# A change to a kernel

A Trainium2 kernel in raw Bass. Each change is traced through the code before it is run; then its result is given, and at the end why.

## The inputs

From the reference program:

~~~python
kernel_name = 'mk_macaron_d1_jaxref_r8_382a0a'
~~~

The reference program's inputs, by name, type and shape:

~~~text
L0_attn_x: float32 [1, 1024, 256]
L0_attn_Wq: float32 [256, 256]
L0_attn_Wk: float32 [256, 64]
L0_attn_Wv: float32 [256, 64]
L0_attn_Wo: float32 [256, 256]
L0_attn_bo: float32 [256]
L0_ffn_router_weight: float32 [8, 256]
L0_ffn_e_score_correction_bias: float32 [8]
L0_ffn_gate_w: float32 [8, 176, 256]
L0_ffn_up_w: float32 [8, 176, 256]
L0_ffn_down_w: float32 [8, 256, 176]
L0_ffn_shared_gate_w: float32 [352, 256]
L0_ffn_shared_up_w: float32 [352, 256]
L0_ffn_shared_down_w: float32 [256, 352]
~~~

## The kernel

This version passes the check below. Parts that the changes do not touch are left out, as marked.

~~~python
from contextlib import ExitStack
import concourse.bass as bass
from concourse import mybir
F32 = mybir.dt.float32
F32R = mybir.dt.float32r
BF16 = mybir.dt.bfloat16
I32 = mybir.dt.int32
ALU = mybir.AluOpType
ACT = mybir.ActivationFunctionType
AX_X = mybir.AxisListType.X
P = 128
T = 1024
TT = T // P
H = 256
HC = H // P
E = 8
NG = 4
I_MOE = 176
I_SHARED = 352
SH_BLOCKS = -(-I_SHARED // P)
RT_BLOCKS = E * I_MOE // P
BLOCKS = SH_BLOCKS + RT_BLOCKS
HALF = 512
STEPS = 2 * BLOCKS
WARM = 18
LAST = BLOCKS - 2
GU = 4 * P
WB = GU + H
SCALE = 2.5
EPS = 1e-5
HEADS = 16
KV = 4
QG = HEADS // KV
D = 16
UNITS = TT * KV
QK_SCALE = 0.25
NEG = -1e30
GR = 2 * D
C_WQ = 0
C_WK = C_WQ + HC * QG * P
C_WV = C_WK + HC * P
C_WO = C_WV + HC * KV * D
C_RW = C_WO + QG * H
C_END = C_RW + HC * E
def macaron_kernel(nc, x_in, w_blocks, w_small, row_kind, router_bias, out_bias, out):
    with ExitStack() as ctx:
        def sb(name, shape, dt=F32, stack=ctx):
            return stack.enter_context(nc.sbuf_tensor(name, shape, dt))
        def sem(name):
            return ctx.enter_context(nc.semaphore(name))
        psum = ctx.enter_context(nc.psum_tensor("psum", [P, 8, 512], F32))
        bank = [psum[:, i, :] for i in range(8)]
        x = sb("x", [P, TT, H])
        xh = sb("xh", [P, HC, T], F32R)
        xl = sb("xl", [P, HC, T], F32R)
# ... lines 56 to 61 left out
        ident = sb("ident", [P, P])
# ... lines 63 to 71 left out
        mv = sb("mv", [P, TT, 2])
        ve = sb("ve", [P, TT])
        lnv = sb("lnv", [P, TT])
        rs = sb("rs", [P, TT])
# ... lines 76 to 83 left out
            cwb = sb("cwb", [P, RT_BLOCKS + 1, T], F32, ffn_stack)
# ... lines 85 to 108 left out
            rexp = sb("rexp", [P, QG, KV, GR], F32, attn_stack)
            rden = sb("rden", [P, QG * P], F32, attn_stack)
            att = sb("att", [P, QG * P], F32, attn_stack)
            oh = sb("oh", [P, QG * P], F32R, attn_stack)
            ol = sb("ol", [P, QG * P], F32R, attn_stack)
        wsm = cwb[:, RT_BLOCKS - 2:RT_BLOCKS + 1, :].rearrange("p a b -> p (a b)")
        xn = act_h[:, :, :].rearrange("p a (b n) -> p (a b) n", n=H)
        cw_dram = nc.dram_tensor("cw_dram", (TT * E, P), F32, kind="Internal").ap()
        s_x = [sem(f"s_x{k}") for k in range(2)]
# ... lines 118 to 128 left out
        s_ve = sem("s_ve")
        s_ln = sem("s_ln")
        s_rs = sem("s_rs")
        s_xn = sem("s_xn")
        s_xt = sem("s_xt")
        s_xh = sem("s_xh")
        s_xl = sem("s_xl")
# ... lines 136 to 143 left out
        s_ones = sem("s_ones")
# ... lines 145 to 177 left out
        s_pal = [sem(f"s_pal{k}") for k in range(2)]
# ... lines 179 to 183 left out
        s_vr = [sem(f"s_vr{k}") for k in range(2)]
# ... lines 185 to 188 left out
        s_rden = sem("s_rden")
        s_att = sem("s_att")
        s_oh = sem("s_oh")
        s_ol = sem("s_ol")
        s_wo = sem("s_wo")
        s_x2 = sem("s_x2")
        s_out = sem("s_out")
        PAIRS = TT // 2
        block = ctx.enter_context(nc.Block())
        def small_part(k):
            return slice(k * C_RW // 3, (k + 1) * C_RW // 3)
        def block_cols(b, a, z):
# ... lines 201 to 215 left out
        N_CWB = [sum(len(expert_runs(b)) for b in range(RT_BLOCKS) if stage_of(b) == k) for k in range(3)]
# ... lines 217 to 287 left out
        def _(pool):
# ... lines 289 to 307 left out
            def low_gate_up(b, r, n):
                pool.wait_ge(s_guh, n)
                pool.tensor_tensor(wl[:, r, 0:GU], block_cols(b, 0, GU), wh[:, r, 0:GU].bitcast(F32),
                                   ALU.subtract).then_inc(s_gul, 1)
            def low_down(b, r, n):
                pool.wait_ge(s_dwh, n)
                pool.tensor_tensor(wl[:, r, GU:WB], block_cols(b, GU, WB), wh[:, r, GU:WB].bitcast(F32),
                                   ALU.subtract).then_inc(s_dwl, 1)
            def first_low_parts(f):
                for b in range(2):
                    low_gate_up(b, b, BLOCKS * f + b + 1)
                    low_down(b, b, BLOCKS * f + b + 1)
            def low_parts(f):
                n = BLOCKS * f + 1
                low_gate_up(2, 0, n + 2)
                with pool.Fori(1, LAST // 2) as j:
                    for k in range(2):
                        low_gate_up(2 * j + k + 1, 1 - k, n + 2 * j + k + 1)
                        low_down(2 * j + k, k, n + 2 * j + k)
                low_gate_up(LAST + 1, 1, n + LAST + 1)
                low_down(LAST, 0, n + LAST)
                low_down(LAST + 1, 1, n + LAST + 1)
# ... lines 330 to 356 left out
            def own_tile(j, k, first=False):
                u, s = 8 * j + k, k % 2
                if not (first and k < 2):
                    pool.wait_ge(s_av, u - 1)
                for w, there in ((0, s_pah[1]), (1, s_pal[1])):
                    pool.wait_ge(there, u + 1)
                    pool.tensor_tensor(idle_p[:, 2 * s + w:2 * s + w + 1], kinds[:, 0:1], kinds[:, 1:2], ALU.add)
                    pool.affine_select(out=pcur[:, s, w, :].rearrange("p (h q) -> p h q", h=QG),
                                       in_=pall[:, s, w, :].rearrange("p (h q) -> p h q", h=QG),
                                       compare_op=ALU.is_ge, fill=0.0, base=0,
                                       pattern=[[0, QG], [1, P]], channel_multiplier=-1).then_inc(s_pm, 1)
            def heads_low(i):
                pool.wait_ge(s_oh, i + 1)
                if not (isinstance(i, int) and i == 0):
                    pool.wait_ge(s_wo, i)
                pool.tensor_tensor(ol[:], att[:], oh[:].bitcast(F32), ALU.subtract).then_inc(s_ol, 1)
            def unit_pair(j, first=False):
                for k in range(8):
                    own_tile(j, k, first)
                    if k == 5:
                        heads_low(2 * j)
                    if k == 1 and not first:
                        heads_low(2 * j - 1)
            unit_pair(0, True)
            with pool.Fori(1, TT // 2) as j:
                unit_pair(j)
            heads_low(TT - 1)
            first_low_parts(1)
            low_parts(1)
        @block.scalar
        def _(act):
            def inv_std(p, h):
                ts = slice(h * TT // 2, (h + 1) * TT // 2)
                act.wait_ge(s_ve, 2 * p + h + 1)
                act.activation(lnv[:, ts], ve[:, ts], ACT.Ln).then_inc(s_ln, 1)
                act.wait_ge(s_ln, 4 * p + 2 * h + 1)
                act.activation(rs[:, ts], lnv[:, ts], ACT.Exp, scale=-0.5).then_inc(s_ln, 1)
            def highs(p, h):
                for b in (2 * h, 2 * h + 1):
                    act.wait_ge(s_xt, PAIRS * p + b + 1)
                    act.activation(xh[:, :, 2 * P * b:2 * P * (b + 1)],
                                   bank[b].rearrange("p (c n) -> p c n", c=HC), ACT.Copy).then_inc(s_xh, 1)
            def high_gate_up(b, r, last):
                if last is not None:
                    act.wait_ge(s_u, last + 1)
                act.activation(wh[:, r, 0:GU], block_cols(b, 0, GU), ACT.Copy).then_inc(s_guh, 1)
            def high_down(b, r, last):
                if last is not None:
                    act.wait_ge(s_down, last + 1)
                act.activation(wh[:, r, GU:WB], block_cols(b, GU, WB), ACT.Copy).then_inc(s_dwh, 1)
            def half_step(f, j, k, first=False, last=False):
                s = STEPS * f + 4 * j + k
                act.wait_ge(s_g, s + 1)
                if not first:
                    act.wait_ge(s_hl, s - 3)
                act.activation(act_h[:, k, :], bank[4 + 2 * (k % 2)], ACT.Silu).then_inc(s_silu, 1)
                if first:
                    if k == 3:
                        high_gate_up(2, 0, s - 1)
                elif last:
                    if k == 0:
                        high_gate_up(LAST + 1, 1, s - 1)
                elif k % 2 == 0:
                    high_gate_up(2 * j + k // 2 + 1, (k // 2 + 1) % 2, s - 1)
                if last and k == 3 and f == 0:
                    act.preload_act_table_set("natural_log_exp_and_others")
                act.wait_ge(s_h, s + 1)
                if not first:
                    act.wait_ge(s_down, s - 3)
                act.activation(hh[:, k, :], act_h[:, k, :], ACT.Copy).then_inc(s_hh, 1)
                if last:
                    if k < 2:
                        high_down(LAST + k, k, s - 2)
                elif k % 2 == 0 and not first:
                    high_down(2 * j + k // 2, k // 2, s - 2)
            def first_blocks(f, b):
                if f == 0:
                    act.wait_ge(s_w[b], 16)
                high_gate_up(b, b, STEPS * f - 2 + b if f else None)
                high_down(b, b, STEPS * f - 2 + b if f else None)
            def ffn(f):
                def split_small(k):
                    if f == 0:
                        act.activation(ah[:, small_part(k)], wsm[:, small_part(k)], ACT.Copy).then_inc(s_ah, 1)
                half_step(f, 0, 0, first=True)
                if f == 0:
                    act.wait_ge(s_small, 16)
                split_small(0)
                half_step(f, 0, 1, first=True)
                split_small(1)
                act.wait_ge(s_logit, f + 1)
                act.activation(r8[:, 0, :], r8[:, 1, :], ACT.Exp, scale=-1.0).then_inc(s_er, 1)
                half_step(f, 0, 2, first=True)
                split_small(2)
                if f == 0:
                    act.wait_ge(s_w[2], 16 * 4)
                half_step(f, 0, 3, first=True)
                half_step(f, 1, 0)
                act.wait_ge(s_cwt, f + 1)
                act.activation(cwt[:], bank[7][0:TT * E, 0:P], ACT.Copy).then_inc(s_cwc, 1)
                for k in range(1, 4):
                    half_step(f, 1, k)
                with act.Fori(2, LAST // 2) as j:
                    for k in range(4):
                        half_step(f, j, k)
                for k in range(4):
                    half_step(f, LAST // 2, k, last=True)
            act.preload_act_table_set("natural_log_exp_and_others")
            for h in range(2):
                inv_std(0, h)
                first_blocks(0, h)
                highs(0, h)
            act.wait_ge(s_router, 16)
            act.activation(rw[:, :, 0, :], wsm[:, C_RW:C_END].rearrange("p (c e) -> p c e", c=HC), ACT.Copy).then_inc(s_rh, 1)
            ffn(0)
            inv_std(1, 0)
            for h in range(2):
                a, z = h * TT // 2, (h + 1) * TT // 2
                if h == 0:
                    highs(1, 0)
                    inv_std(1, 1)
                act.wait_ge(s_kp, h + 1)
                act.activation(kh[:, HALF * h:HALF * (h + 1)], bank[4], ACT.Copy).then_inc(s_kh, 1)
                for g in range(QG):
                    n = QG * h + g
                    act.wait_ge(s_qp, n + 1)
                    if n >= 2:
                        act.wait_ge(s_qs, n - 1)
                    act.activation(qh[:, n % 2, :], bank[5 + g % 2], ACT.Copy, scale=QK_SCALE).then_inc(s_qh, 1)
                    if g % 2 == 0:
                        act.activation(qb[:, 0, :], bank[5], ACT.Copy, scale=kinds[:, 0:1]).then_inc(s_qb, 1)
                    if n == 1:
                        highs(1, 1)
                    if g == 1:
                        act.wait_ge(s_v, h + 1)
                        act.activation(vc[:, a + 1:z + 1, :, 0:D], vf[:, a + 1:z + 1, :, :], ACT.Copy).then_inc(s_vch, 1)
                    if g == 2:
                        act.wait_ge(s_vd, h + 1)
                        act.activation(vdc[:, a:z, :, 0:D], vd[:, a:z], ACT.Copy).then_inc(s_vch, 1)
            for b in range(2):
                first_blocks(1, b)
            def unit(j, k, first=False):
                u = 8 * j + k
                s = k % 2
                if not (first and k == 0):
                    probs_high(u - 1, 1 - s, first and k < 3)
                if not (first and k < 2):
                    act.wait_ge(s_pt[1], u - 1)
                if k % 4 == 0 and not first:
                    act.wait_ge(s_rexp, 2 * j + k // 4 - 1)
                for h in range(QG):
                    lo = (h % 2) * 2 * P
                    if h % 2 == 0:
                        act.wait_ge(s_nm, 2 * u + h // 2 + 1)
                    i = act.activation(prob[:, s, h * P:(h + 1) * P], bank[2 * s + h // 2][:, lo:lo + P],
                                       ACT.Exp, bias=nmax[:, s, h:h + 1], accum_out=psums[:, k // 4, k % 4, h:h + 1])
                    if h % 2:
                        i.then_inc(s_exp[h // 2], 1)
                if k in (1, 5) and not (first and k == 1):
                    inverse_sums(2 * j + (-1 if k == 1 else 0))
                if k in (2, 6) and not (first and k == 2):
                    heads_high(2 * j + (-1 if k == 2 else 0))
            def probs_high(u, s, first):
                for b in range(2):
                    act.wait_ge(s_pt[b], u + 1)
                    if not first and b == 0:
                        act.wait_ge(s_av, u - 1)
                    act.activation(pall[:, s, 0, 2 * P * b:2 * P * (b + 1)], bank[4 + 3 * b][:, 0:2 * P], ACT.Copy)\
                       .then_inc(s_pah[b], 1)
            def inverse_sums(i):
                act.wait_ge(s_rt, i + 1)
                if not (isinstance(i, int) and i == 0):
                    act.wait_ge(s_att, i)
                act.activation(rden[:], bank[5], ACT.Copy).then_inc(s_rden, 1)
            def heads_high(i):
                act.wait_ge(s_att, i + 1)
                if not (isinstance(i, int) and i == 0):
                    act.wait_ge(s_wo, i)
                act.activation(oh[:], att[:], ACT.Copy).then_inc(s_oh, 1)
            for k in range(8):
                unit(0, k, True)
            with act.Fori(1, TT // 2) as j:
                for k in range(8):
                    unit(j, k)
            probs_high(UNITS - 1, 1, False)
            inverse_sums(TT - 1)
            heads_high(TT - 1)
            for h in range(2):
                inv_std(2, h)
                highs(2, h)
            ffn(1)
        @block.tensor
        def _(pe):
            def prep(p, h):
                if p == 0:
                    pe.wait_ge(s_pool, 6)
                for b in (2 * h, 2 * h + 1):
                    pe.wait_ge(s_xn, PAIRS * p + b + 1)
                    for c in range(HC):
                        for t in range(2):
                            at = (2 * c + t) * P
                            i = pe.transpose(bank[b][:, at:at + P], xn[:, 2 * b + t, c * P:(c + 1) * P], ident[:])
                    i.then_inc(s_xt, 1)
            def product(dst, left, right, n_left=None, first=True):
                pairs = [(0, 0), (0, 1), (1, 0)]
                chunks = len(left[0])
                for c in range(chunks):
                    for n, (a, b) in enumerate(pairs):
                        i = pe.matmul(dst, left[a][c], right[b][c], start=first and c == 0 and n == 0,
                                      stop=c == chunks - 1 and n == 2, skip_group_check=not first)
                return i
            def cols(w, at, n):
                return [w[:, at + c * n:at + (c + 1) * n] for c in range(HC)]
            def gate_up(f, j, k, t, r, first=False):
                s = STEPS * f + 4 * j + k
                if first:
                    pe.wait_ge(s_xl, PAIRS * 2 * f + 2 * t + 2)
                pe.wait_ge(s_gul, BLOCKS * f + 2 * j + r + 1)
                if not (first and k < 2):
                    pe.wait_ge(s_h, s - 1)
                for n, sm in ((0, s_g), (1, s_u)):
                    left = [[w[:, r, (2 * n + c) * P:(2 * n + c + 1) * P] for c in range(HC)] for w in (wh, wl)]
                    right = [[v[:, c, HALF * t:HALF * (t + 1)] for c in range(HC)] for v in (xh, xl)]
                    product(bank[4 + 2 * (k % 2) + n], left, right).then_inc(sm, 1)
# ... lines 581 to 598 left out
                                      rw[:, c, :, :].rearrange("p a e -> p (a e)"), start=n == 0, stop=n == 2 * HC - 1)
                i.then_inc(s_lp, 1)
            def ffn(f):
                gate_up(f, 0, 0, 0, 0, True)
                prep(2 * f, 1)
                gate_up(f, 0, 1, 0, 1, True)
                if f == 0:
                    pe.wait_ge(s_rl, 1)
                pe.wait_ge(s_xl, PAIRS * (2 * f + 1))
                logits()
                open_sums((0, 1))
                down(f, 0, 0, 0, 0)
                gate_up(f, 0, 2, 1, 0, True)
                down(f, 0, 1, 0, 1)
                gate_up(f, 0, 3, 1, 1, True)
                pe.wait_ge(s_logit, f + 1)
                open_sums((2, 3))
                gate_up(f, 1, 0, 0, 0)
                down(f, 0, 2, 1, 0)
                pe.wait_ge(s_h, STEPS * f + 4)
                pe.wait_ge(s_cw, f + 1)
                pe.transpose(bank[7][0:TT * E, 0:P], r8[:, 6, :], ident[:]).then_inc(s_cwt, 1)
                pe.wait_ge(s_cwc, f + 1)
                gate_up(f, 1, 1, 1, 0)
                down(f, 0, 3, 1, 1)
                def rest_of_pair(j):
                    gate_up(f, j, 2, 0, 1)
                    down(f, j, 0, 0, 0)
                    gate_up(f, j, 3, 1, 1)
                    down(f, j, 1, 1, 0)
                with pe.Fori(1, LAST // 2 - 1) as j:
                    rest_of_pair(j)
                    gate_up(f, j + 1, 0, 0, 0)
                    down(f, j, 2, 0, 1)
                    gate_up(f, j + 1, 1, 1, 0)
                    down(f, j, 3, 1, 1)
                z = LAST // 2
                rest_of_pair(z - 1)
                gate_up(f, z, 0, 0, 0)
                down(f, z - 1, 2, 0, 1)
                gate_up(f, z, 1, 0, 1)
                down(f, z - 1, 3, 1, 1)
                gate_up(f, z, 2, 1, 0)
                down(f, z, 0, 0, 0)
                down(f, z, 1, 0, 1)
                gate_up(f, z, 3, 1, 1)
                down(f, z, 2, 1, 0)
                down(f, z, 3, 1, 1)
# ... lines 647 to 649 left out
            for n in range(WARM):
                pe.matmul(bank[7], zeros[:, 0:P], zeros[:], start=True, stop=True)
            prep(0, 0)
            ffn(0)
            prep(1, 0)
            for h in range(2):
                pe.wait_ge(s_xl, PAIRS + 2 * h + 2)
                if h:
                    pe.wait_ge(s_kl, h)
                product(bank[4], parts(C_WK, P), xs(HALF * h, HALF * (h + 1))).then_inc(s_kp, 1)
                if h:
                    pe.wait_ge(s_v, h)
# ... lines 662 to 691 left out
            def turn(u, s, first=False):
                for b in range(2):
                    pe.wait_ge(s_exp[b], u + 1)
                    if not first:
                        pe.wait_ge(s_pal[b], u)
                    for h in range(2):
                        at = (2 * b + h) * P
                        i = pe.transpose(bank[4 + 3 * b][:, h * P:(h + 1) * P], prob[:, s, at:at + P], ident[:])
                    i.then_inc(s_pt[b], 1)
            def values(j, g, s, r, first=False):
                i = 2 * j + r
                pe.wait_ge(s_pal[1], 4 * i + g + 1)
                if g == 0:
                    pe.wait_ge(s_vr[r], 32 * (j + 1))
                    if not first:
                        pe.wait_ge(s_att, i)
                cs = slice(g * P, (g + 1) * P)
                for w in range(2):
                    o = g == 0 and w == 0
                    pe.matmul(bank[6], vprev[:, r, cs], pall[:, s, w, :], start=o, stop=False, skip_group_check=True)
                for w in range(2):
                    pe.wait_ge(s_pm, 8 * i + 2 * g + w + 1)
                    m = pe.matmul(bank[6], vdiff[:, r, cs], pcur[:, s, w, :], start=False, stop=g == KV - 1 and w == 1, skip_group_check=True)
                m.then_inc(s_av, 1)
            def turn_sums(i):
                pe.wait_ge(s_rexp, i + 1)
                if not (isinstance(i, int) and i == 0):
                    pe.wait_ge(s_x2, i)
                for h in range(QG):
                    m = pe.transpose(bank[5][:, h * P:(h + 1) * P], rexp[:, h, :, :].rearrange("p g r -> p (g r)"), ident[:])
                m.then_inc(s_rt, 1)
            def project(i):
                pe.wait_ge(s_ol, i + 1)
                left = [[v[:, h * P:(h + 1) * P] for h in range(QG)] for v in (oh, ol)]
                right = [[w[:, C_WO + h * H:C_WO + (h + 1) * H] for h in range(QG)] for w in (ah, al)]
                product(bank[5][:, 0:H], left, right).then_inc(s_wo, 1)
            def step(j, k, first=False):
                scores(j, k, first)
                if not (first and k == 0):
                    turn(8 * j + k - 1, (k + 1) % 2, first and k == 1)
                if k in (5, 1) and not (first and k == 1):
                    turn_sums(2 * j + (0 if k == 5 else -1))
                if not (first and k < 2):
                    values(j + (k - 2) // 8, (k - 2) % 4, k % 2, ((k - 2) // 4) % 2, first and k < 6)
                if k in (0, 4) and not (first):
                    project(2 * j + (-1 if k == 4 else -2))
            for k in range(8):
                if k == 1:
                    pe.wait_ge(s_kl, 2)
                    pe.wait_ge(s_qs, 2 * QG)
                step(0, k, True)
            with pe.Fori(1, TT // 2) as j:
                for k in range(8):
                    step(j, k)
            turn(UNITS - 1, 1)
            values(TT // 2 - 1, 2, 0, 1)
            project(TT - 2)
            turn_sums(TT - 1)
            values(TT // 2 - 1, 3, 1, 1)
            project(TT - 1)
            prep(2, 0)
            ffn(1)
        @block.vector
        def _(dve):
            links = [0]
            def link(i):
                links[0] += 1
                i.then_inc(s_dve, 1)
                dve.wait_ge(s_dve, links[0])
            def bn(h):
                for t in range(h * TT // 2, (h + 1) * TT // 2):
                    i = dve.bn_stats(bst[:, t, :], x[:, t, :])
                link(i)
            def variance(h):
                tiles = range(h * TT // 2, (h + 1) * TT // 2)
                ts = slice(tiles[0], tiles[-1] + 1)
                for t in tiles:
                    i = dve.bn_aggr(mv[:, t, :], bst[:, t, :])
                link(i)
                dve.tensor_scalar(ve[:, ts], mv[:, ts, 1], EPS, None, ALU.add).then_inc(s_ve, 1)
            def norm(p, h):
                tiles = range(h * TT // 2, (h + 1) * TT // 2)
                ts = slice(tiles[0], tiles[-1] + 1)
                dve.wait_ge(s_ln, 4 * p + 2 * h + 2)
                link(dve.scalar_tensor_tensor(out=nt[:, 0, ts], in0=ve[:, ts], scalar=-0.5, in1=rs[:, ts],
                                              op0=ALU.mult, op1=ALU.mult))
                link(dve.tensor_tensor(nt[:, 1, ts], nt[:, 0, ts], rs[:, ts], ALU.mult))
                link(dve.scalar_tensor_tensor(out=rs[:, ts], in0=nt[:, 1, ts], scalar=1.5, in1=rs[:, ts],
                                              op0=ALU.add, op1=ALU.mult))
                for b in (2 * h, 2 * h + 1):
                    for t in (2 * b, 2 * b + 1):
                        i = dve.tensor_scalar(xn[:, t, :], x[:, t, :], mv[:, t, 0:1], rs[:, t:t + 1],
                                              ALU.subtract, ALU.mult)
                    i.then_inc(s_xn, 1)
            def lows(p, h):
                for b in (2 * h, 2 * h + 1):
                    dve.wait_ge(s_xh, PAIRS * p + b + 1)
                    cs = slice(2 * P * b, 2 * P * (b + 1))
                    dve.tensor_tensor(xl[:, :, cs], bank[b].rearrange("p (c n) -> p c n", c=HC),
                                      xh[:, :, cs].bitcast(F32), ALU.subtract).then_inc(s_xl, 1)
            def route_scores(f):
                dve.wait_ge(s_lp, f + 1)
                lg = bank[3][:, 0:2 * TT * E].rearrange("p (t a e) -> p t a e", a=2, e=E)
                link(dve.tensor_copy(v3(r8[:, 0, :], E), lg[:, :, 0, :]))
                dve.tensor_tensor(v3(r8[:, 1, :], E), lg[:, :, 1, :], v3(r8[:, 0, :], E), ALU.add).then_inc(s_logit, 1)
            def rank(vals, n, tie, above, equal, dst):
                a = vals.unsqueeze(3).to_broadcast([P, TT, n, n])
# ... lines 799 to 834 left out
            def half_step(f, j, k, row=None, meanwhile=None):
                s = STEPS * f + 4 * j + k
                h = act_h[:, k, :]
                dve.wait_ge(s_silu, s + 1)
                if row is not None:
                    n = s + 1 - 4 * (f + 1)
                    dve.tensor_tensor(h, h, row, ALU.mult).then_inc(s_cwm, 1)
                    dve.wait_ge(s_cwm, n)
                dve.wait_ge(s_u, s + 1)
                dve.tensor_tensor(h, bank[5 + 2 * (k % 2)], h, ALU.mult).then_inc(s_h, 1)
                if meanwhile:
                    meanwhile()
                dve.wait_ge(s_hh, s + 1)
                dve.tensor_tensor(hl[:, k, :], h, hh[:, k, :].bitcast(F32), ALU.subtract).then_inc(s_hl, 1)
            def finish(f, h):
                dve.wait_ge(s_down, STEPS * (f + 1) - 2 + 2 * h)
                for b in (2 * h, 2 * h + 1):
                    xs = x[:, 2 * b:2 * b + 2, :].rearrange("p t h -> p (t h)")
                    i = dve.scalar_tensor_tensor(out=xs, in0=bank[b], scalar=0.5, in1=xs, op0=ALU.mult, op1=ALU.add)
                    i.then_inc(s_fin, 1)
            def ffn(f):
                def row_of(b, t):
                    if isinstance(b, int):
                        b = max(b - SH_BLOCKS + 1, 0)
                        return cwb[:, b, HALF * t:HALF * (t + 1)]
                    return cwb[:, bass.ds(b - SH_BLOCKS + 1, 1), HALF * t:HALF * (t + 1)].rearrange("p a n -> p (a n)")
                def pair(j):
                    for k in range(4):
                        half_step(f, j, k, row_of(2 * j + k // 2, k % 2))
                half_step(f, 0, 0)
                half_step(f, 0, 1)
                route_scores(f)
                route_groups(f)
                half_step(f, 0, 2)
                route_experts(f)
                half_step(f, 0, 3)
                dve.wait_ge(s_ones, f + 1)
                half_step(f, 1, 0, row_of(2, 0))
                half_step(f, 1, 1, row_of(2, 1))
                dve.wait_ge(s_cwb[0], 16 * N_CWB[0] * (f + 1))
                half_step(f, 1, 2, row_of(3, 0))
                half_step(f, 1, 3, row_of(3, 1))
                dve.wait_ge(s_cwb[1], 16 * N_CWB[1] * (f + 1))
                with dve.Fori(2, 4) as j:
                    pair(j)
                dve.wait_ge(s_cwb[2], 16 * N_CWB[2] * (f + 1))
                with dve.Fori(4, LAST // 2) as j:
                    pair(j)
                z = LAST // 2
                half_step(f, z, 0, row_of(LAST, 0))
                half_step(f, z, 1, row_of(LAST + 1, 0))
                half_step(f, z, 2, row_of(LAST, 1))
                finish(f, 0)
                if f == 0:
                    dve.wait_ge(s_fin, 2)
                    bn(0)
                half_step(f, z, 3, row_of(LAST + 1, 1), (lambda: variance(0)) if f == 0 else None)
                if f == 0:
                    norm(1, 0)
                finish(f, 1)
            dve.wait_ge(s_x[0], 16)
            bn(0)
            variance(0)
            norm(0, 0)
            dve.wait_ge(s_x[1], 16)
            bn(1)
            variance(1)
            lows(0, 0)
            norm(0, 1)
            lows(0, 1)
            ffn(0)
            def keys_low(h):
                cs = slice(HALF * h, HALF * (h + 1))
                dve.wait_ge(s_kh, h + 1)
                dve.tensor_tensor(kl[:, cs], bank[4], kh[:, cs].bitcast(F32), ALU.subtract).then_inc(s_kl, 1)
            def take_values(h):
                dve.wait_ge(s_vp, h + 1)
                dve.tensor_copy(vf[:, 1 + h * TT // 2:1 + (h + 1) * TT // 2, :, :],
                                bank[7][:, 0:TT // 2 * KV * D].rearrange("p (t g d) -> p t g d", t=TT // 2, g=KV)).then_inc(s_v, 1)
            def both_parts(h):
                for g in range(QG):
                    n = QG * h + g
                    dve.wait_ge(s_qh, n + 1)
                    if g % 2:
                        dve.tensor_scalar(qb[:, 1, :], bank[6], kinds[:, 0:1], None, ALU.mult).then_inc(s_qd, 1)
                        dve.wait_ge(s_qd, n // 2 + 1)
                    else:
                        dve.wait_ge(s_qb, n // 2 + 1)
                    dve.scalar_tensor_tensor(out=qs[:, g, HALF * h:HALF * (h + 1)],
                                             in0=qh[:, n % 2, :].bitcast(F32), scalar=kinds[:, 1:2], in1=qb[:, n % 2, :],
                                             op0=ALU.mult, op1=ALU.add).then_inc(s_qs, 1)
                    if n == 1:
                        lows(1, 1)
            lows(1, 0)
            dve.wait_ge(s_fin, PAIRS)
            bn(1)
            variance(1)
            keys_low(0)
            norm(1, 1)
            take_values(0)
            both_parts(0)
            keys_low(1)
            take_values(1)
            both_parts(1)
            def pick_max(j, k):
                u, s = 8 * j + k, k % 2
                for b in range(2):
                    v = bank[2 * s + b].rearrange("p (h w k) -> p h w k", h=2, w=2)
                    dve.wait_ge(s_qk[b], u + 1)
                    dve.memset(idle[:, 2 * s + b:2 * s + b + 1], 0.0)
                    dve.copy_predicated(v[:, :, 0, :], sel_q[:].bitcast(I32), v[:, :, 1, :]).then_inc(s_sel, 1)
                for b in range(2):
                    v = bank[2 * s + b].rearrange("p (h w k) -> p h w k", h=2, w=2)
                    dve.wait_ge(s_sel, 2 * u + b + 1)
                    dve.tensor_reduce(nmax[:, s, 2 * b:2 * b + 2], v[:, :, 0, :], AX_X, ALU.max, negate=True).then_inc(s_nm, 1)
            def probs_low(u, s):
                for b in range(2):
                    cs = slice(2 * P * b, 2 * P * (b + 1))
                    dve.wait_ge(s_pah[b], u + 1)
                    dve.tensor_tensor(pall[:, s, 1, cs], bank[4 + 3 * b][:, 0:2 * P], pall[:, s, 0, cs].bitcast(F32),
                                      ALU.subtract).then_inc(s_pal[b], 1)
            def invert_sums(i, k):
                dve.wait_ge(s_exp[1], 4 * i + 4)
                dve.reciprocal(rsums[:], psums[:, k, :, :]).then_inc(s_rd, 1)
                if not (isinstance(i, int) and i == 0):
                    dve.wait_ge(s_rt, i)
                dve.wait_ge(s_rd, i + 1)
                dve.tensor_copy(rexp[:], rsums[:].rearrange("p g h -> p h g").unsqueeze(3).to_broadcast([P, QG, KV, GR]))\
                   .then_inc(s_rexp, 1)
            def normalise(i):
                dve.wait_ge(s_av, 4 * i + 4)
                if not (isinstance(i, int) and i == 0):
                    dve.wait_ge(s_ol, i)
                dve.wait_ge(s_rden, i + 1)
                dve.tensor_tensor(att[:], bank[6], rden[:], ALU.mult).then_inc(s_att, 1)
            def add_heads(i):
                dve.wait_ge(s_wo, i + 1)
                xs = x[:, i, :] if isinstance(i, int) else x[:, bass.ds(i, 1), :].rearrange("p a n -> p (a n)")
                dve.tensor_tensor(xs, bank[5][:, 0:H], xs, ALU.add).then_inc(s_x2, 1)
            def step(j, k, first=False):
                pick_max(j, k)
                if not (first and k == 0):
                    probs_low(8 * j + k - 1, (k + 1) % 2)
                if k == 4:
                    invert_sums(2 * j, 0)
                if k == 0 and not first:
                    invert_sums(2 * j - 1, 1)
                if k == 5:
                    normalise(2 * j)
                if k == 1 and not first:
                    normalise(2 * j - 1)
                if k in (0, 4) and not first:
                    add_heads(2 * j + (-1 if k == 4 else -2))
            dve.wait_ge(s_pads, 2)
            for k in range(8):
                step(0, k, True)
            dve.wait_ge(s_xb, TT)
            with dve.Fori(1, TT // 2) as j:
                for k in range(8):
                    step(j, k)
            probs_low(UNITS - 1, 1)
            invert_sums(TT - 1, 1)
            add_heads(TT - 2)
            normalise(TT - 1)
            add_heads(TT - 1)
            dve.wait_ge(s_x2, TT)
            dve.memset(cwb[:, 0, :], 1.0).then_inc(s_ones, 1)
            bn(0)
            variance(0)
            norm(2, 0)
            bn(1)
            variance(1)
            lows(2, 0)
            norm(2, 1)
            lows(2, 1)
            ffn(1)
def _lay_out(np, a):
    def hidden_rows(shared, routed):
        pad = np.zeros((SH_BLOCKS * P - I_SHARED, H), np.float32)
        rows = np.concatenate([shared, pad, routed.reshape(E * I_MOE, H)])
        return rows.reshape(BLOCKS, P, H)
# ... lines 1016 to 1037 left out
def kernel(**inputs):
# ... lines 1039 to 1044 left out
    args = [nc.dram_tensor(k, v.shape, _mybir.dt.from_np(v.dtype), kind="ExternalInput").ap() for k, v in arrays.items()]
    out = nc.dram_tensor("out_dram", (1, T, H), F32, kind="ExternalOutput").ap()
# ... lines 1047 to 1049 left out
~~~

## The check

Each version is built for the chip and then run in the instruction-level simulator with its race detector on. The run must end, and the outputs must be finite and agree with the reference within bounds. A version can fail by a data race, a semaphore race, a deadlock, NaN or inf, wrong values, a read of memory that it has not written, or a refusal by the build. The simulator fills memory that was never written with NaN and refuses most reads of bytes that still belong to an earlier tile.

## Change 1, to the kernel above

~~~diff
--- before.py
+++ after.py
@@ -111,6 +111,7 @@
             att = sb("att", [P, QG * P], F32, attn_stack)
             oh = sb("oh", [P, QG * P], F32R, attn_stack)
             ol = sb("ol", [P, QG * P], F32R, attn_stack)
+            xn2 = sb("xn2", [P, 2, 2, H], F32, attn_stack)
         wsm = cwb[:, RT_BLOCKS - 2:RT_BLOCKS + 1, :].rearrange("p a b -> p (a b)")
         xn = act_h[:, :, :].rearrange("p a (b n) -> p (a b) n", n=H)
         cw_dram = nc.dram_tensor("cw_dram", (TT * E, P), F32, kind="Internal").ap()
@@ -194,6 +195,13 @@
         s_x2 = sem("s_x2")
         s_out = sem("s_out")
         PAIRS = TT // 2
+        LASTJ = TT // 2 - 1
+        def half_tiles(h):
+            return slice(h * TT // 2, (h + 1) * TT // 2)
+        def pair_tiles(b):
+            return slice(2 * b, 2 * b + 2)
+        def turn_bank(b):
+            return bank[(5, 5, 0, 1)[b]]
         block = ctx.enter_context(nc.Block())
         def small_part(k):
             return slice(k * C_RW // 3, (k + 1) * C_RW // 3)
@@ -370,32 +378,43 @@
                 if not (isinstance(i, int) and i == 0):
                     pool.wait_ge(s_wo, i)
                 pool.tensor_tensor(ol[:], att[:], oh[:].bitcast(F32), ALU.subtract).then_inc(s_ol, 1)
-            def unit_pair(j, first=False):
+            def unit_pair(j, first=False, between={}):
                 for k in range(8):
                     own_tile(j, k, first)
                     if k == 5:
                         heads_low(2 * j)
                     if k == 1 and not first:
                         heads_low(2 * j - 1)
+                    if k in between:
+                        between[k]()
             unit_pair(0, True)
-            with pool.Fori(1, TT // 2) as j:
+            with pool.Fori(1, LASTJ) as j:
                 unit_pair(j)
+            unit_pair(LASTJ, between={
+                0: lambda: low_gate_up(0, 0, BLOCKS + 1), 2: lambda: low_gate_up(1, 1, BLOCKS + 2),
+                3: lambda: low_down(0, 0, BLOCKS + 1), 6: lambda: low_down(1, 1, BLOCKS + 2)})
             heads_low(TT - 1)
-            first_low_parts(1)
+            pool.wait_ge(s_vr[1], 32 * TT // 2)
+            pool.memset(cwb[:, 0, :], 1.0).then_inc(s_ones, 1)
             low_parts(1)
         @block.scalar
         def _(act):
-            def inv_std(p, h):
-                ts = slice(h * TT // 2, (h + 1) * TT // 2)
-                act.wait_ge(s_ve, 2 * p + h + 1)
+            def inv_std(n, ts):
+                act.wait_ge(s_ve, n + 1)
                 act.activation(lnv[:, ts], ve[:, ts], ACT.Ln).then_inc(s_ln, 1)
-                act.wait_ge(s_ln, 4 * p + 2 * h + 1)
+                act.wait_ge(s_ln, 2 * n + 1)
                 act.activation(rs[:, ts], lnv[:, ts], ACT.Exp, scale=-0.5).then_inc(s_ln, 1)
             def highs(p, h):
                 for b in (2 * h, 2 * h + 1):
                     act.wait_ge(s_xt, PAIRS * p + b + 1)
                     act.activation(xh[:, :, 2 * P * b:2 * P * (b + 1)],
                                    bank[b].rearrange("p (c n) -> p c n", c=HC), ACT.Copy).then_inc(s_xh, 1)
+            def inv_std_pair(b):
+                inv_std(4 + b, pair_tiles(b))
+            def highs_pair(b):
+                act.wait_ge(s_xt, 2 * PAIRS + b + 1)
+                act.activation(xh[:, :, 2 * P * b:2 * P * (b + 1)], turn_bank(b).rearrange("p (c n) -> p c n", c=HC),
+                               ACT.Copy).then_inc(s_xh, 1)
             def high_gate_up(b, r, last):
                 if last is not None:
                     act.wait_ge(s_u, last + 1)
@@ -463,18 +482,18 @@
                     half_step(f, LAST // 2, k, last=True)
             act.preload_act_table_set("natural_log_exp_and_others")
             for h in range(2):
-                inv_std(0, h)
+                inv_std(h, half_tiles(h))
                 first_blocks(0, h)
                 highs(0, h)
             act.wait_ge(s_router, 16)
             act.activation(rw[:, :, 0, :], wsm[:, C_RW:C_END].rearrange("p (c e) -> p c e", c=HC), ACT.Copy).then_inc(s_rh, 1)
             ffn(0)
-            inv_std(1, 0)
+            inv_std(2, half_tiles(0))
             for h in range(2):
                 a, z = h * TT // 2, (h + 1) * TT // 2
                 if h == 0:
                     highs(1, 0)
-                    inv_std(1, 1)
+                    inv_std(3, half_tiles(1))
                 act.wait_ge(s_kp, h + 1)
                 act.activation(kh[:, HALF * h:HALF * (h + 1)], bank[4], ACT.Copy).then_inc(s_kh, 1)
                 for g in range(QG):
@@ -495,11 +514,13 @@
                         act.activation(vdc[:, a:z, :, 0:D], vd[:, a:z], ACT.Copy).then_inc(s_vch, 1)
             for b in range(2):
                 first_blocks(1, b)
-            def unit(j, k, first=False):
+            def unit(j, k, first=False, before=None):
                 u = 8 * j + k
                 s = k % 2
                 if not (first and k == 0):
                     probs_high(u - 1, 1 - s, first and k < 3)
+                if before:
+                    before()
                 if not (first and k < 2):
                     act.wait_ge(s_pt[1], u - 1)
                 if k % 4 == 0 and not first:
@@ -523,11 +544,11 @@
                         act.wait_ge(s_av, u - 1)
                     act.activation(pall[:, s, 0, 2 * P * b:2 * P * (b + 1)], bank[4 + 3 * b][:, 0:2 * P], ACT.Copy)\
                        .then_inc(s_pah[b], 1)
-            def inverse_sums(i):
+            def inverse_sums(i, at=bank[5]):
                 act.wait_ge(s_rt, i + 1)
                 if not (isinstance(i, int) and i == 0):
                     act.wait_ge(s_att, i)
-                act.activation(rden[:], bank[5], ACT.Copy).then_inc(s_rden, 1)
+                act.activation(rden[:], at, ACT.Copy).then_inc(s_rden, 1)
             def heads_high(i):
                 act.wait_ge(s_att, i + 1)
                 if not (isinstance(i, int) and i == 0):
@@ -535,15 +556,19 @@
                 act.activation(oh[:], att[:], ACT.Copy).then_inc(s_oh, 1)
             for k in range(8):
                 unit(0, k, True)
-            with act.Fori(1, TT // 2) as j:
+            with act.Fori(1, LASTJ) as j:
                 for k in range(8):
                     unit(j, k)
+            for k in range(8):
+                unit(LASTJ, k, before={3: lambda: highs_pair(0), 7: lambda: highs_pair(1)}.get(k))
+                if k in (0, 3, 6):
+                    inv_std_pair(k // 3)
             probs_high(UNITS - 1, 1, False)
-            inverse_sums(TT - 1)
+            highs_pair(2)
+            inverse_sums(TT - 1, bank[2])
             heads_high(TT - 1)
-            for h in range(2):
-                inv_std(2, h)
-                highs(2, h)
+            inv_std_pair(3)
+            highs_pair(3)
             ffn(1)
         @block.tensor
         def _(pe):
@@ -557,6 +582,13 @@
                             at = (2 * c + t) * P
                             i = pe.transpose(bank[b][:, at:at + P], xn[:, 2 * b + t, c * P:(c + 1) * P], ident[:])
                     i.then_inc(s_xt, 1)
+            def turn_pair(b):
+                pe.wait_ge(s_xn, 2 * PAIRS + b + 1)
+                for c in range(HC):
+                    for t in range(2):
+                        at = (2 * c + t) * P
+                        i = pe.transpose(turn_bank(b)[:, at:at + P], xn2[:, b % 2, t, c * P:(c + 1) * P], ident[:])
+                i.then_inc(s_xt, 1)
             def product(dst, left, right, n_left=None, first=True):
                 pairs = [(0, 0), (0, 1), (1, 0)]
                 chunks = len(left[0])
@@ -599,9 +631,6 @@
                                       rw[:, c, :, :].rearrange("p a e -> p (a e)"), start=n == 0, stop=n == 2 * HC - 1)
                 i.then_inc(s_lp, 1)
             def ffn(f):
-                gate_up(f, 0, 0, 0, 0, True)
-                prep(2 * f, 1)
-                gate_up(f, 0, 1, 0, 1, True)
                 if f == 0:
                     pe.wait_ge(s_rl, 1)
                 pe.wait_ge(s_xl, PAIRS * (2 * f + 1))
@@ -650,6 +679,9 @@
             for n in range(WARM):
                 pe.matmul(bank[7], zeros[:, 0:P], zeros[:], start=True, stop=True)
             prep(0, 0)
+            gate_up(0, 0, 0, 0, 0, True)
+            prep(0, 1)
+            gate_up(0, 0, 1, 0, 1, True)
             ffn(0)
             prep(1, 0)
             for h in range(2):
@@ -713,18 +745,18 @@
                     pe.wait_ge(s_pm, 8 * i + 2 * g + w + 1)
                     m = pe.matmul(bank[6], vdiff[:, r, cs], pcur[:, s, w, :], start=False, stop=g == KV - 1 and w == 1, skip_group_check=True)
                 m.then_inc(s_av, 1)
-            def turn_sums(i):
+            def turn_sums(i, at=bank[5]):
                 pe.wait_ge(s_rexp, i + 1)
                 if not (isinstance(i, int) and i == 0):
                     pe.wait_ge(s_x2, i)
                 for h in range(QG):
-                    m = pe.transpose(bank[5][:, h * P:(h + 1) * P], rexp[:, h, :, :].rearrange("p g r -> p (g r)"), ident[:])
+                    m = pe.transpose(at[:, h * P:(h + 1) * P], rexp[:, h, :, :].rearrange("p g r -> p (g r)"), ident[:])
                 m.then_inc(s_rt, 1)
-            def project(i):
+            def project(i, at=bank[5]):
                 pe.wait_ge(s_ol, i + 1)
                 left = [[v[:, h * P:(h + 1) * P] for h in range(QG)] for v in (oh, ol)]
                 right = [[w[:, C_WO + h * H:C_WO + (h + 1) * H] for h in range(QG)] for w in (ah, al)]
-                product(bank[5][:, 0:H], left, right).then_inc(s_wo, 1)
+                product(at[:, 0:H], left, right).then_inc(s_wo, 1)
             def step(j, k, first=False):
                 scores(j, k, first)
                 if not (first and k == 0):
@@ -740,16 +772,31 @@
                     pe.wait_ge(s_kl, 2)
                     pe.wait_ge(s_qs, 2 * QG)
                 step(0, k, True)
-            with pe.Fori(1, TT // 2) as j:
+            with pe.Fori(1, LASTJ) as j:
                 for k in range(8):
                     step(j, k)
+            for k in range(8):
+                if k == 4:
+                    pe.wait_ge(s_xl, 2 * PAIRS + 1)
+                step(LASTJ, k)
+                if k in (2, 6):
+                    pe.wait_ge(s_rden, 2 * LASTJ + k // 4)
+                    turn_pair(k // 4)
             turn(UNITS - 1, 1)
-            values(TT // 2 - 1, 2, 0, 1)
+            values(LASTJ, 2, 0, 1)
+            turn_pair(2)
+            pe.wait_ge(s_xl, 2 * PAIRS + 2)
             project(TT - 2)
-            turn_sums(TT - 1)
-            values(TT // 2 - 1, 3, 1, 1)
-            project(TT - 1)
-            prep(2, 0)
+            turn_sums(TT - 1, bank[2])
+            values(LASTJ, 3, 1, 1)
+            pe.wait_ge(s_pal[0], UNITS)
+            pe.wait_ge(s_x2, TT - 1)
+            gate_up(1, 0, 0, 0, 0, True)
+            project(TT - 1, bank[3])
+            pe.wait_ge(s_att, TT)
+            pe.wait_ge(s_pal[1], UNITS)
+            gate_up(1, 0, 1, 0, 1, True)
+            turn_pair(3)
             ffn(1)
         @block.vector
         def _(dve):
@@ -758,31 +805,41 @@
                 links[0] += 1
                 i.then_inc(s_dve, 1)
                 dve.wait_ge(s_dve, links[0])
-            def bn(h):
-                for t in range(h * TT // 2, (h + 1) * TT // 2):
+            def tiles(ts):
+                return range(ts.start, ts.stop)
+            def bn(ts):
+                for t in tiles(ts):
                     i = dve.bn_stats(bst[:, t, :], x[:, t, :])
                 link(i)
-            def variance(h):
-                tiles = range(h * TT // 2, (h + 1) * TT // 2)
-                ts = slice(tiles[0], tiles[-1] + 1)
-                for t in tiles:
+            def variance(ts):
+                for t in tiles(ts):
                     i = dve.bn_aggr(mv[:, t, :], bst[:, t, :])
                 link(i)
                 dve.tensor_scalar(ve[:, ts], mv[:, ts, 1], EPS, None, ALU.add).then_inc(s_ve, 1)
-            def norm(p, h):
-                tiles = range(h * TT // 2, (h + 1) * TT // 2)
-                ts = slice(tiles[0], tiles[-1] + 1)
-                dve.wait_ge(s_ln, 4 * p + 2 * h + 2)
+            def norm(n, ts, to):
+                dve.wait_ge(s_ln, 2 * n + 2)
                 link(dve.scalar_tensor_tensor(out=nt[:, 0, ts], in0=ve[:, ts], scalar=-0.5, in1=rs[:, ts],
                                               op0=ALU.mult, op1=ALU.mult))
                 link(dve.tensor_tensor(nt[:, 1, ts], nt[:, 0, ts], rs[:, ts], ALU.mult))
                 link(dve.scalar_tensor_tensor(out=rs[:, ts], in0=nt[:, 1, ts], scalar=1.5, in1=rs[:, ts],
                                               op0=ALU.add, op1=ALU.mult))
-                for b in (2 * h, 2 * h + 1):
-                    for t in (2 * b, 2 * b + 1):
-                        i = dve.tensor_scalar(xn[:, t, :], x[:, t, :], mv[:, t, 0:1], rs[:, t:t + 1],
-                                              ALU.subtract, ALU.mult)
-                    i.then_inc(s_xn, 1)
+                for t in tiles(ts):
+                    i = dve.tensor_scalar(to(t), x[:, t, :], mv[:, t, 0:1], rs[:, t:t + 1], ALU.subtract, ALU.mult)
+                    if t % 2:
+                        i.then_inc(s_xn, 1)
+            def norm_half(p, h):
+                norm(2 * p + h, half_tiles(h), lambda t: xn[:, t, :])
+            def bn_pair(b):
+                dve.wait_ge(s_x2, 2 * b + 2)
+                bn(pair_tiles(b))
+                variance(pair_tiles(b))
+            def norm_pair(b):
+                norm(4 + b, pair_tiles(b), lambda t: xn2[:, b % 2, t % 2, :])
+            def lows_pair(b):
+                dve.wait_ge(s_xh, 2 * PAIRS + b + 1)
+                cs = slice(2 * P * b, 2 * P * (b + 1))
+                dve.tensor_tensor(xl[:, :, cs], turn_bank(b).rearrange("p (c n) -> p c n", c=HC),
+                                  xh[:, :, cs].bitcast(F32), ALU.subtract).then_inc(s_xl, 1)
             def lows(p, h):
                 for b in (2 * h, 2 * h + 1):
                     dve.wait_ge(s_xh, PAIRS * p + b + 1)
@@ -887,20 +944,20 @@
                 finish(f, 0)
                 if f == 0:
                     dve.wait_ge(s_fin, 2)
-                    bn(0)
-                half_step(f, z, 3, row_of(LAST + 1, 1), (lambda: variance(0)) if f == 0 else None)
+                    bn(half_tiles(0))
+                half_step(f, z, 3, row_of(LAST + 1, 1), (lambda: variance(half_tiles(0))) if f == 0 else None)
                 if f == 0:
-                    norm(1, 0)
+                    norm_half(1, 0)
                 finish(f, 1)
             dve.wait_ge(s_x[0], 16)
-            bn(0)
-            variance(0)
-            norm(0, 0)
+            bn(half_tiles(0))
+            variance(half_tiles(0))
+            norm_half(0, 0)
             dve.wait_ge(s_x[1], 16)
-            bn(1)
-            variance(1)
+            bn(half_tiles(1))
+            variance(half_tiles(1))
             lows(0, 0)
-            norm(0, 1)
+            norm_half(0, 1)
             lows(0, 1)
             ffn(0)
             def keys_low(h):
@@ -927,10 +984,10 @@
                         lows(1, 1)
             lows(1, 0)
             dve.wait_ge(s_fin, PAIRS)
-            bn(1)
-            variance(1)
+            bn(half_tiles(1))
+            variance(half_tiles(1))
             keys_low(0)
-            norm(1, 1)
+            norm_half(1, 1)
             take_values(0)
             both_parts(0)
             keys_low(1)
@@ -967,14 +1024,16 @@
                     dve.wait_ge(s_ol, i)
                 dve.wait_ge(s_rden, i + 1)
                 dve.tensor_tensor(att[:], bank[6], rden[:], ALU.mult).then_inc(s_att, 1)
-            def add_heads(i):
+            def add_heads(i, at=bank[5]):
                 dve.wait_ge(s_wo, i + 1)
                 xs = x[:, i, :] if isinstance(i, int) else x[:, bass.ds(i, 1), :].rearrange("p a n -> p (a n)")
-                dve.tensor_tensor(xs, bank[5][:, 0:H], xs, ALU.add).then_inc(s_x2, 1)
-            def step(j, k, first=False):
+                dve.tensor_tensor(xs, at[:, 0:H], xs, ALU.add).then_inc(s_x2, 1)
+            def step(j, k, first=False, between=None):
                 pick_max(j, k)
                 if not (first and k == 0):
                     probs_low(8 * j + k - 1, (k + 1) % 2)
+                if between:
+                    between()
                 if k == 4:
                     invert_sums(2 * j, 0)
                 if k == 0 and not first:
@@ -989,24 +1048,26 @@
             for k in range(8):
                 step(0, k, True)
             dve.wait_ge(s_xb, TT)
-            with dve.Fori(1, TT // 2) as j:
+            with dve.Fori(1, LASTJ) as j:
                 for k in range(8):
                     step(j, k)
+            bn_pair(0)
+            for k in range(8):
+                step(LASTJ, k, between=(lambda: lows_pair(0)) if k == 4 else None)
+                if k in (2, 5):
+                    bn_pair(k // 2)
+                if k in (1, 4, 7):
+                    norm_pair(k // 3)
+            lows_pair(1)
             probs_low(UNITS - 1, 1)
             invert_sums(TT - 1, 1)
+            lows_pair(2)
             add_heads(TT - 2)
             normalise(TT - 1)
-            add_heads(TT - 1)
-            dve.wait_ge(s_x2, TT)
-            dve.memset(cwb[:, 0, :], 1.0).then_inc(s_ones, 1)
-            bn(0)
-            variance(0)
-            norm(2, 0)
-            bn(1)
-            variance(1)
-            lows(2, 0)
-            norm(2, 1)
-            lows(2, 1)
+            add_heads(TT - 1, bank[3])
+            bn_pair(3)
+            norm_pair(3)
+            lows_pair(3)
             ffn(1)
 def _lay_out(np, a):
     def hidden_rows(shared, routed):
~~~

### Trace

1. The diff, in order.
 - SBUF: `xn2` [P,2,2,H] is added to `attn_stack` (4 KiB per partition).
 - Names: `LASTJ` = 3, `half_tiles`, `pair_tiles`, `turn_bank` (pairs 0,1,2,3 to banks 5,5,0,1).
 - Pool: iteration j=3 is peeled from the loop. Four low parts of blocks 0 and 1 run inside it. The memset of `cwb[:, 0, :]` with `s_ones` moves here behind `s_vr[1]`.
 - Scalar: `inv_std(n, ts)` is indexed by `s_ve`/`s_ln`. New `inv_std_pair`, `highs_pair` and `before`; j=3 is peeled; `inverse_sums(7)` reads bank 2.
 - Tensor: `turn_pair` is new. The first two gate_ups and `prep` leave `ffn`. j=3 is peeled with waits on `s_xl` and `s_rden`. The tail uses banks 2 and 3.
 - Vector: `bn`, `variance` and `norm` take slices. New `bn_pair`, `norm_pair` and `lows_pair`; j=3 is peeled; the old tail goes.

2. `xn2` space and contents. The other attention buffers are partly left out, so no total can be formed. Pair b uses slot b%2, written by `norm_pair(b)` before `turn_pair(b)` reads it behind `s_xn` ≥ 8+b+1. Could `norm_pair(2)` overwrite slot 0 before the tensor engine reads it? `norm_pair(2)` is at vector k=7, after `lows_pair(0)` at k=4, which waits `s_xh` ≥ 9. That increment follows `s_xt` ≥ 9, the completion of `turn_pair(0)`. Slot 1 is guarded likewise by `lows_pair(1)` before `norm_pair(3)`.

3. Counts. The two passes before attention leave `s_ve` = 4, `s_ln` = 8, `s_xn` = `s_xt` = `s_xh` = `s_xl` = 8.
 - `inv_std(4+b)` waits `s_ve` ≥ 5+b, which `variance` in `bn_pair(b)` supplies. It then waits `s_ln` ≥ 2(4+b)+1, and `norm_pair(b)` waits 2(4+b)+2; both match.
 - `norm` increments `s_xn` at odd t: twice per half, once per pair.

4. `x` readiness. After the shortened loop (j=1,2), vector `add_heads` has run for tiles 0 to 3, so `s_x2` = 4. `bn_pair(0)` waits 2. `bn_pair(1)` at k=2 waits 4. `bn_pair(2)` at k=5 waits 6, after `add_heads(5)` at k=4. `bn_pair(3)` waits 8 at the tail. `link` uses a Python count, and every call is outside a hardware loop, so its values stay right.

5. Pool. `low_gate_up(0, 0, BLOCKS + 1)` waits `s_guh`, incremented by `first_blocks(1, 0)` before scalar attention begins. The order of blocks 0 then 1 is kept on `s_gul` and on `s_dwl`. For the memset, 32*8//2 = 128 equals the last threshold of `values`, 32*(3+1). `heads_low(7)` before it follows `s_oh` ≥ 8, hence `s_att` ≥ 8 and `s_av` ≥ 32. What lies under `cwb[:, 0, :]` in the attention layout is in left-out lines, so that overlay stays open.

6. Bank 5 in the peeled j=3, tensor engine.
 - k=0: `project(4)`. k=1: `turn_sums(5)` waits `s_x2` ≥ 5, then scalar `inverse_sums(5)` raises `s_rden` to 6.
 - k=2: after `step`, wait `s_rden` ≥ 6+0, then `turn_pair(0)` writes bank 5. The reader of bank 5 is done by that wait.
 - k=4: before `step`, wait `s_xl` ≥ 9, so both readers of the turned pair are done before `project(5)` overwrites bank 5.
 - k=5: `turn_sums(6)` waits `s_x2` ≥ 6. k=6: `s_rden` ≥ 7, then `turn_pair(1)`. `project(6)` comes behind `s_xl` ≥ 10.
 No bank race shows. The question left is whether each wait can be met where it stands.

7. Can `pe.wait_ge(s_xl, 2 * PAIRS + 1)` at k=4 be met? The tensor engine stands there before `step(LASTJ, 4)`, whose first call is `scores(j, k, first)` for unit u = 28.
 - The ninth `s_xl` increment is made only by `lows_pair(0)`: `step(LASTJ, k, between=(lambda: lows_pair(0)) if k == 4 else None)`.
 - In vector `step`, `pick_max(j, k)` comes first, then `probs_low(27, ...)`, then `between()`.
 - `pick_max(3, 4)` waits `dve.wait_ge(s_qk[b], u + 1)`, that is `s_qk[b]` ≥ 29.

8. Could `s_qk` already be 29? The body of `scores` is left out, so only its calls are evidence. The tensor engine has called it 8 times for j=0, 16 times in the loop, and 4 times for j=3 (k=0..3): 28 calls for units 0 to 27. Might `scores` run one unit ahead? In the version that passes, all of j=1..3 runs in one `Fori` body, and k=7 of the last trip cannot be skipped, so a uniform lead of one unit would issue unit 32 of 32. `step` also turns unit `8 * j + k - 1` after the scores of k, and only `turn(UNITS - 1, 1)` follows the loop; this fits one unit per call. Vector `pick_max` and scalar `unit` number units the same way. So unit 28's scores come from the call behind the wait.

9. The other parties at that moment. Vector k=1 has done `norm_pair(0)`, k=2 `bn_pair(1)`, k=3 its ordinary work. Scalar unit k=3 runs `highs_pair(0)`, with `s_xt` = 9 from tensor k=2, so `s_xh` reaches 9. The input of `lows_pair(0)` is therefore ready, but the vector engine never reaches it. It sits in `pick_max(3, 4)` for `s_qk[0]` ≥ 29 while the tensor engine sits for `s_xl` ≥ 9. Each needs an instruction behind the other's wait. The Trainium skill's "PSUM — Partial Sum Buffer" page calls the VectorE queue strict FIFO and says tensor matmuls keep program order; its TensorE page lets only LDWEIGHTS be pulled ahead, so nothing steps past either wait.

10. Remaining places, briefly. `turn_pair(2)` writes bank 0 after `turn(31)` has waited `s_exp[b]` ≥ 32, so unit 30's scores were read. `turn_sums(7)` in bank 2 and `project(7)` in bank 3 are behind the same wait. `gate_up(1,0,0)` needs banks 4 and 5: `s_pal[0]` ≥ 32 and `s_x2` ≥ 7 cover them. `gate_up(1,0,1)` needs banks 6 and 7: `s_att` ≥ 8 and `s_pal[1]` ≥ 32 cover them. `s_xl` ≥ 10 there is met by `lows_pair(1)`, which precedes `probs_low(31)` and is not blocked by the tensor tail.

11. Weighing. The cycle of steps 7 to 9 holds on every schedule and is met at unit 28, before the tail and before the moved memset takes effect. The open points, the overlay under `cwb[:, 0, :]` and the space for `xn2`, rest on unseen lines. The forecast is a hang between the tensor and vector engines in the peeled iteration; the small doubt is the unseen body of `scores`.

Verdict before the run: it deadlocks (chance of passing: 6 in 100).

### Result

The version deadlocked.

~~~text
DeadlockException: Deadlock detected!
simulate(): machine quiescent with 20 timeline(s) still parked — deadlock:
  core 0 I-1297: parked on SemWait { wait: SyncWait { sync_type: semaphore, id: 168, ant_name: Some("s_pt0"), wait_mode: sem_ge_imm, wait_value: Some(28), wait_reg: None }, receive_overhead_ns: 4 }
  core 0 I-249: parked on SemWait { wait: SyncWait { sync_type: semaphore, id: 127, ant_name: Some("s_cwc"), wait_mode: sem_ge_imm, wait_value: Some(2), wait_reg: None }, receive_overhead_ns: 0 }
  core 0 I-2835: parked on SemWait { wait: SyncWait { sync_type: semaphore, id: 121, ant_name: Some("s_xl"), wait_mode: sem_ge_imm, wait_value: Some(9), wait_reg: None }, receive_overhead_ns: 12 }
  core 0 I-4427: parked on SemWait { wait: SyncWait { sync_type: semaphore, id: 162, ant_name: Some("s_qk0"), wait_mode: sem_ge_imm, wait_value: Some(29), wait_reg: None }, receive_overhead_ns: 7 }
[cut]
~~~

## Trying a fix

Steps 7 to 9 found this: `s_xl` at 9 is the tensor wait before `step(LASTJ, 4)`, `s_qk0` at 29 is `pick_max(3, 4)`, and `s_pt0` at 28 is scalar `probs_high(27)`, starved behind them. `lows_pair(0)` must precede `pick_max(3, 4)`. The message is cut.

~~~diff
--- before.py
+++ after.py
@@ -1054,5 +1054,5 @@
             bn_pair(0)
             for k in range(8):
-                step(LASTJ, k, between=(lambda: lows_pair(0)) if k == 4 else None)
+                step(LASTJ, k, between=(lambda: lows_pair(0)) if k == 3 else None)
                 if k in (2, 5):
                     bn_pair(k // 2)
~~~

At k=3 the vector engine needs `s_xh` at 9 from `highs_pair(0)` in scalar unit 27, fed by `turn_pair(0)` after tensor k=2. None of these needs unit 28, so the cycle opens. Counts and the protection of `xn2` stay the same. The earlier hang may have hidden a fault in the tail or in the overlay under `cwb[:, 0, :]`, which rests on left-out lines; the printed tail waits appear satisfiable. Chance of passing: 84 in 100.

The patched version passed the check.

The run confirms that drawing `lows_pair(0)` forward to k=3 cures the cycle; the patched version was not run on a chip. The cause's "must precede `pick_max(3, 4)`" is too strong: the tensor wait could instead stand after `scores`, `turn` and `values`, before `project(5)`. There unit 28's scores would not wait for `lows_pair(0)`; under the patch they still do, since the tensor wait stands before them.

## Why change 1 failed

The deciding rule comes from the code: each engine meets its waits in program order, so a wait is safe only if nothing its supplier must finish first lies behind it. Before the change no wait on `s_xl` stood in the printed parts of the attention steps. Bank 5 was handed between `turn_sums` and `project` under `s_ol`, `s_att`, `s_rden` and `s_x2`, so nothing printed there held a unit's scores back for a turned pair of the next pass.

A chip would hang too. The Trainium skill's hang-debugging page names unsatisfiable semaphore waits as a cause, and no order of events meets these.

The trace in hindsight. Step 7 decided it, by placing `lows_pair(0)` behind `pick_max(3, 4)` and the tensor wait before `scores`. Step 8 inferred from the call pattern that unit 28's scores come from the blocked call, since the body of `scores` is left out; the parked wait on `s_qk0` bears that out. Steps 7 to 9 did not follow the second leg, from `probs_low(27, 1)` through `probs_high(27)` to `turn(27, 1)`. Because of it, moving the tensor wait just past `scores` would not have been enough. The patched version settles the doubts of steps 2 and 5 about `xn2` space and the bytes under `cwb[:, 0, :]` as far as the simulator check goes, since it changes neither.

To carry over. When a wait guarding a reused PSUM bank is added to a software-pipelined step, list what its supplier engine does before the awaited increment. Then either place the wait after every instruction those earlier waits need but before the overwrite, or move the supplier ahead of them.
